# A change to a kernel

A Trainium2 kernel in raw Bass. Each change is traced through the code before it is run; then its result is given, and at the end why.

## The inputs

From the reference program:

~~~python
kernel_name = 'mk_gnn_preln_d4_gnn_r8_69f7ee'
~~~

The reference program's inputs, by name, type and shape:

~~~text
x: float32 [12500, 64]
src: int32 [200000]
dst: int32 [200000]
edge_attr_16: float32 [200000, 16]
edge_type_8: int32 [200000]
edge_weight: float32 [200000]
edge_weight1: float32 [200000, 1]
node_type_4: int32 [12500]
L0_gnn_Wk: float32 [4, 64, 64]
L0_gnn_Wq: float32 [4, 64, 64]
L0_gnn_Wv: float32 [4, 64, 64]
L0_gnn_Wa: float32 [4, 64, 64]
L0_gnn_rel_att: float32 [4, 8, 16, 16]
L0_gnn_rel_msg: float32 [4, 8, 16, 16]
L0_gnn_rel_pri: float32 [4, 8]
L1_gnn_Wa: float32 [64, 64]
L1_gnn_att_w: float32 [128, 1]
L1_gnn_Wg: float32 [64, 64]
L1_gnn_gate_w: float32 [192, 1]
L2_gnn_coeff: float32 [64, 4]
L3_gnn_W1: float32 [144, 64]
L3_gnn_b1: float32 [64]
L3_gnn_W2: float32 [144, 64]
L3_gnn_b2: float32 [64]
L3_gnn_W3: float32 [144, 64]
L3_gnn_b3: float32 [64]
~~~

## The kernel

This version passes the check below. Parts that the changes do not touch are left out, as marked.

~~~python
from contextlib import ExitStack
import numpy as np
import concourse.bass as bass
from concourse import mybir
ALU = mybir.AluOpType
ACT = mybir.ActivationFunctionType
AX = mybir.AxisListType.X
F32 = mybir.dt.float32
BF16 = mybir.dt.bfloat16
F16 = mybir.dt.float16
I32 = mybir.dt.int32
U32 = mybir.dt.uint32
P = 128
N = 12500
E = 200000
D = 64
H = 4
# ... lines 18 to 21 left out
T = -(-N // P)
# ... lines 23 to 25 left out
CN = 46
J = -(-E // (P * CN)) * CN
NCN = J // CN
C = 23
NC = J // C
# ... lines 31 to 34 left out
C1 = C + 1
HF = D // 2
GRP = 14
assert T % GRP == 0
GROUPS = T // GRP
LNG = 8
LNGS = -(-T // LNG)
HOT = GROUPS * P // 2
# ... lines 43 to 45 left out
RING = 28
STEP = 4
SHARE = 5
assert STAT <= P and J % STEP == 0 and RING % STEP == 0
# ... lines 50 to 52 left out
ROUND = float(3 * 2 ** 22)
R0 = D + 2 * H
R1 = D + 3 + D
R3 = D + ED
G1 = 2 * D + 2
K17 = D + ED + 1
BATCH = 3
UNIT = 8
ARENA = 25600
# ... lines 62 to 67 stand in the diff
def wait(eng, sem, value):
    if isinstance(value, int) and value <= 0:
        return
    eng.wait_ge(sem, value)
    if not isinstance(value, int) and eng is CARRIER.get("sync"):
        eng.sem_inc(CARRIER["passed"], 1)
CARRIER = {}
# ... lines 75 to 81 left out
def sl(i, scale, offset, size):
    start = i * scale + offset
    return slice(start, start + size) if isinstance(start, int) else bass.ds(start, size)
class Gnn:
    pass
def bc(ap, shape):
    return ap.to_broadcast(shape)
def alloc(nc, ctx):
    g = Gnn()
    def sb(name, shape, dt=F32):
        return ctx.enter_context(nc.sbuf_tensor(name, shape, dt))
    def dram(name, shape, dt=F32):
        return nc.dram_tensor(name, shape, dt, kind="Internal").ap()
# ... lines 95 to 104 stand in the diff
    g.end_i = sb("end_i", [P, T], I32)
    g.deg = sb("deg", [P, T])
    g.onehot_type = sb("types", [P, T, NT])
    g.ident = sb("ident", [P, P])
    g.allT = sb("allT", [P, P])
    g.penT = sb("penT", [P, P])
    g.iota = sb("iota", [P, P])
    g.iota_b = sb("iota_b", [P, P], BF16)
    g.Wkv = sb("Wkv", [P, 2, P])
    g.Wq = sb("Wq", [P, 2, D])
    g.Wout = sb("Wout", [P, NT * D])
    g.Wrel = sb("Wrel", [P, ET, P])
    g.W1 = sb("W1", [P, 132])
    g.w2row = sb("w2row", [P, D])
    g.a2row = sb("a2row", [P, D])
    g.spread_poly = sb("spread_poly", [P, GRP * D])
    g.Wz = sb("Wz", [P, 3, D])
    g.Wt = sb("Wt", [P, 3, D])
    g.E17 = sb("E17", [P, T, ED + 1])
# ... lines 124 to 126 left out
    def new_pool_sem(name):
        made.append(ctx.enter_context(nc.semaphore(f"pool{len(made)}_{name}")))
# ... lines 129 to 138 left out
    g.tab3 = dram("tab3", [NP, D])
# ... lines 140 to 144 left out
def new_sem(nc, ctx, name):
    handle = ctx.enter_context(nc.semaphore(name))
# ... lines 147 to 158 left out
def view(g, at, *shape, dt=F32):
    n = int(np.prod(shape))
    if dt in (BF16, F16):
        ap = g.arena[:, at:at + -(-n // 2)].bitcast(dt)[:, 0:n]
        end = at + -(-n // 2)
    else:
        ap = g.arena[:, at:at + n]
        end = at + n
        if dt != F32:
            ap = ap.bitcast(dt)
    assert end <= ARENA, end
    if len(shape) == 2:
        ap = ap.rearrange("p (a b) -> p a b", b=shape[1])
# ... lines 172 to 177 stand in the diff
    return flat[first * J:last * J].rearrange("(p j) -> p j", j=J)
NORM_OPS = 8
def norm_buffers(g, at):
    xs, at = view(g, at, GRP, D)
    mean, at = view(g, at, GRP)
    var, at = view(g, at, GRP)
    return (xs, mean, var), at
def norm_cols(nc, dve, g, i, bufs, s_n, s_root):
    v = nc.vector
    xs, mean, var = bufs
    cols, full = sl(i, GRP, 0, GRP), [P, GRP, D]
# ... lines 189 to 191 left out
    v.tensor_reduce(mean, xs, AX, ALU.add).then_inc(s_n, 1)
    done(2)
    v.tensor_tensor(g.H[:, cols, :], g.X[:, cols, :], mean.unsqueeze(2).to_broadcast(full), ALU.subtract)\
# ... lines 195 to 198 left out
    v.tensor_reduce(var, xs, AX, ALU.add).then_inc(s_n, 1)
# ... lines 200 to 204 left out
    v.scalar_tensor_tensor(out=g.H[:, cols, :], in0=g.H[:, cols, :], scalar=0.0,
                           in1=var.unsqueeze(2).to_broadcast(full), op0=ALU.max, op1=ALU.mult).then_inc(s_n, 1)
# ... lines 207 to 209 left out
def first_phase(nc, ctx, g, a):
    sem = lambda n: new_sem(nc, ctx, "fp_" + n)
    s_pad, s_din, s_xin, s_ein, s_w, s_wlate, s_wconv, s_zero = map(sem, (
        "pad", "dst_in", "x_in", "edges_in", "weights_in", "late_weights_in", "conv_weights_in", "zeroed"))
    s_const, s_dst, s_prep, s_diff, s_oh, s_samp, s_less, s_taken, s_seg = map(sem, (
        "const", "dst_stored", "search_prepared", "differences", "row_steps", "row_samples", "less", "samples_taken", "segments"))
    s_att, s_attT, s_rel, s_wrel, s_late, s_lv, s_all = map(sem, (
        "att_turned", "att_copied", "att_multiplied", "relations", "late_products", "late_copied", "flags"))
    s_n, s_root, s_hm, s_tr, s_ht, s_kv, s_kvc, s_q, s_tab, s_tca, s_qdone = map(sem, (
        "norm", "root", "masked", "turned", "turned_copied", "kv", "kv_copied", "q_copied", "tab", "tab_copied", "q_stored"))
    s_start, s_look, s_d, s_one = map(sem, ("starts", "ends_stored", "d", "types"))
# ... lines 221 to 240 left out
    at = 0
    q, at = view(g, at, T, D)
    sq = q
    hm, at = view(g, at, GROUP, NT * D)
    ht, kv, tb = ([None] * 2 for _ in range(3))
    tb[0], at = view(g, at, 2, ET, 2 * D)
    ht[0], at = view(g, at, 4 * P)
    for b in range(2):
        kv[b], at = view(g, at, 2 * P)
    zeros, at = view(g, at, J)
    prev, at = view(g, at, 1, dt=I32)
    ty, at = view(g, at, T, dt=I32)
    tyf, at = view(g, at, T)
    ht[1], _ = view(g, at, 4 * P)
    att, at = view(g, at, ET, D)
    pri, at = view(g, at, ET)
    waT, at = view(g, at, 2 * D)
    vecs, at = view(g, at, 8)
    a2cols, at = view(g, at, P)
    steps_at = at
    steps, at = view(g, at, PART * PARTS, dt=BF16)
    attT, _ = view(g, at, ET, D)
    iota_i, at = view(g, at, PART, dt=I32)
    iota_h, at = view(g, at, PART, dt=F16)
# ... lines 265 to 267 left out
    begin_i, at = view(g, at, PARTS, dt=I32)
    begin, at = view(g, at, PARTS)
    heads, at = view(g, at, 1)
    limits, at = view(g, at, PARTS)
    bits, at = view(g, at, SEGS, dt=I32)
    samp, at = view(g, at, 2, S1, dt=BF16)
    delta, at = view(g, at, 2, S1, dt=BF16)
    dm, at = view(g, at, P)
    dm_b, at = view(g, at, P, dt=BF16)
    node_i, at = view(g, at, T1, dt=I32)
    node, at = view(g, at, T1)
    row, at = view(g, at, T1)
    inner_seg, at = view(g, at, T1)
    seg_i, at = view(g, at, T1, dt=I32)
    position, at = view(g, at, T1)
    part_i, at = view(g, at, 1, dt=I32)
    part, at = view(g, at, 1)
    look, at = view(g, at, 1, dt=I32)
    f, at = view(g, at, 8)
# ... lines 287 to 293 left out
    src, idx8 = g.src[:, :], g.spread[:, :].bitcast(I32)
# ... lines 295 to 299 left out
    with ExitStack() as inner:
        bank = lambda n: inner.enter_context(nc.psum_tensor("fp_" + n, [P, 512], F32))
        ps_t = bank("turn")
# ... lines 303 to 310 left out
        def _(sp):
# ... lines 312 to 334 left out
            for rows, width in ((g.rows0, R0), (g.rows1, R1), (g.rows3, R3), (g.rows3b, D)):
                sp.dma_start(rows[EP:EP + P, :], zeros[:, 0:width]).then_inc(s_zero, 16)
                sp.dma_start(rows[EP + P:EP + P + 1, :], zeros[0:1, 0:width]).then_inc(s_zero, 16)
            def blank(piece):
                sp.dma_start(blanks[:, piece, :], zeros.unsqueeze(1).to_broadcast([P, 2, J])).then_inc(s_zero, 16)
# ... lines 340 to 373 left out
        def _(pool):
            pool.memset(g.ident[:, :], 0.0).then_inc(s_const, 1)
            pool.iota(iota_i, pattern=[[1, PART]], base=0, channel_multiplier=0).then_inc(s_const, 1)
            pool.iota(begin_i, pattern=[[PART, PARTS]], base=0, channel_multiplier=0).then_inc(s_const, 1)
            pool.iota(node_i, pattern=[[1, T1]], base=0, channel_multiplier=T).then_inc(s_const, 1)
            pool.iota(part_i, pattern=[[0, 1]], base=0, channel_multiplier=1).then_inc(s_const, 1)
            pool.wait_ge(s_const, 5)
            pool.affine_select(out=g.ident[:, :], in_=g.ident[:, :], compare_op=ALU.not_equal, fill=1.0,
                               base=0, pattern=[[-1, P]], channel_multiplier=1).then_inc(s_const, 1)
            pool.wait_ge(s_const, 6)
            pool.affine_select(out=dm, in_=g.ident[:, :], compare_op=ALU.not_equal, fill=-1.0,
                               base=1, pattern=[[-1, P]], channel_multiplier=1).then_inc(s_const, 1)
# ... lines 386 to 404 left out
        def _(act):
# ... lines 406 to 435 left out
            def copy_turned(i, y):
                act.wait_ge(s_tr, i * PER + (y + 1))
                wait(act, s_kv, i * PER + (y - 1))
                nc.scalar.copy(ht[y % 2], ps_t[:, :]).then_inc(s_ht, 1)
            def copy_kv(i, y):
# ... lines 441 to 443 left out
                nc.scalar.copy(kv[b], ps_k[b][:, 0:2 * P]).then_inc(s_kvc, 1)
# ... lines 445 to 473 left out
        def _(pe):
# ... lines 475 to 479 left out
            for n, ts in enumerate(RUNS):
                wait(pe, s_less, n - 1)
                for slot, t in enumerate(ts):
                    rows = steps[:, t:t + (P - 1) * T + 1:T]
# ... lines 484 to 494 left out
            def turn(i, y):
                if y % PER == 0:
                    pe.wait_ge(s_hm, i + (1 + y // PER))
                wait(pe, s_ht, i * PER + y)
                for z in range(2):
                    for k in range(2):
                        to = (2 * z + k) * P
                        ins = nc.tensor.transpose(ps_t[:, to:to + P], hm[:, 2 * (y % PER) + z, 2 * k * D:2 * k * D + 2 * D],
                                                  g.ident[:, :])
                ins.then_inc(s_tr, 1)
            def project(i, y):
                b = y % 2
                pe.wait_ge(s_ht, i * PER + (y + 1))
# ... lines 508 to 551 left out
            nc.tensor.transpose(ps_w[0:D, P:P + D], g.W1[0:D, 0:D], g.ident[0:D, 0:D]).then_inc(s_late, 1)
# ... lines 553 to 557 left out
        def _(dve):
# ... lines 559 to 568 left out
            v.memset(g.pre[96:P, LAST:J], 0.0).then_inc(s_pad, 1)
# ... lines 570 to 598 left out
            def count_less(n):
                ts = RUNS[n]
                v.tensor_reduce(inner_seg[:, ts[0]:ts[-1] + 1], less[n % 2][:, 0:len(ts), :], AX, ALU.add).then_inc(s_taken, 1)
            for n, ts in enumerate(RUNS):
# ... lines 603 to 606 left out
                v.tensor_tensor(less[n % 2][:, 0:k, :], samples[n % 2][:, 0:k, 0:SEGS],
                                node[:, ts[0]:ts[-1] + 1].unsqueeze(2).to_broadcast([P, k, SEGS]), ALU.is_lt).then_inc(s_less, 1)
# ... lines 609 to 619 left out
            v.tensor_scalar(row, row, float(J), None, ALU.mult).then_inc(s_d, 1)
# ... lines 621 to 623 left out
            def norm_sum(n, ts):
                v.tensor_reduce(mean[:, ts], g.X[:, ts, :], AX, ALU.add).then_inc(s_n, 1)
# ... lines 626 to 632 left out
            def norm_var(n, ts):
# ... lines 634 to 636 left out
                v.tensor_reduce(var[:, ts], sq[:, ts, :], AX, ALU.add).then_inc(s_n, 1)
# ... lines 638 to 648 left out
            def body(i, n):
                wait(dve, s_tr, i * PER)
# ... lines 651 to 682 left out
            v.tensor_tensor(g.keep[:, 1:J], dst[:, 1:J], dst[:, 0:J - 1], ALU.is_equal).then_inc(s_all, 1)
# ... lines 684 to 686 left out
            v.tensor_reduce(f[:, 7:8], g.keep[:, :], AX, ALU.min).then_inc(s_all, 1)
# ... lines 688 to 693 left out
            v.tensor_tensor(window_l, window, node.unsqueeze(2).to_broadcast([P, T1, SEG]), ALU.is_lt).then_inc(s_d, 1)
            dve.wait_ge(s_d, 5)
            v.tensor_reduce(inner_seg, window_l, AX, ALU.add).then_inc(s_d, 1)
# ... lines 697 to 699 left out
            v.tensor_tensor(g.deg[:, :], position[:, 1:T1], position[:, 0:T], ALU.subtract).then_inc(s_d, 1)
            v.tensor_scalar(node, node, float(EP), None, ALU.add)
            v.tensor_scalar(ends, position[:, 1:T1], 1.0 + EP, None, ALU.subtract).then_inc(s_d, 1)
# ... lines 703 to 705 left out
            v.tensor_tensor(start, position[:, 0:T], node[:, 0:T], ALU.subtract).then_inc(s_d, 1)
# ... lines 707 to 711 left out
            v.tensor_scalar(g.end_i[:, :], ends, float(EP), None, ALU.add).then_inc(s_start, 1)
# ... lines 713 to 717 left out
            v.tensor_scalar(f[:, 1:2], part, float(J), float(J), ALU.mult, ALU.add)
# ... lines 719 to 721 left out
            v.tensor_tensor(f[:, 4:5], f[:, 0:1], f[:, 2:3], ALU.subtract).then_inc(s_d, 1)
            dve.wait_ge(s_d, 13)
            v.tensor_tensor(f[:, 5:6], f[:, 3:4], g.keep[:, 0:1], ALU.mult).then_inc(s_d, 1)
# ... lines 725 to 729 left out
            v.tensor_copy(g.allT[:, :], ps_w[:, 0:P]).then_inc(s_all, 1)
            v.tensor_copy(a2cols[0:D, :], vecs[0:D, 1:2].to_broadcast([D, P]))
            v.tensor_copy(waT[0:D, 0:D], ps_w[0:D, P:P + D])
            v.tensor_copy(waT[0:D, D:2 * D], ps_w[0:D, P:P + D]).then_inc(s_lv, 1)
            dve.wait_ge(s_all, 5)
            v.tensor_scalar(g.penT[:, :], g.allT[:, :], 1.0, BIG, ALU.subtract, ALU.mult)
            dve.wait_ge(s_late, 2)
# ... lines 737 to 747 stand in the diff
                .then_inc(s_gath[b], 16)
def store_rows(eng, i, b, rows, width, out, s_rows, s_stored):
    wait(eng, s_rows, i * 2 + (b + 1))
    dest = rows[0:EP, :].rearrange("(p j) f -> p j f", p=P)[:, sl(i, 2 * C, b * C, C), 0:width]
    eng.dma_start(dest, out[b]).then_inc(s_stored[b], 16)
def to_psum(nc, act, copies, s_flags):
    for to, of in copies:
        ins = nc.scalar.copy(to, of)
    ins.then_inc(s_flags, 1)
def attention_edges_phase(nc, ctx, g):
    sem = lambda n: new_sem(nc, ctx, "ae_" + n)
    s_init, s_qt, s_qe, s_prod, s_score, s_max, s_diff, s_args, s_exp, s_half, s_second, s_wtd, s_rows = map(sem, (
        "init", "q_taken", "q_spread", "products", "scores", "maxima", "diffs", "exp_args", "exps", "first_half",
        "second_exps", "weighted", "rows"))
    s_qin, s_st, s_copied, s_chained, s_cm, s_qc = map(sem, ("q_in", "stored", "copied", "chained", "carried", "q_carried"))
    s_gath = [pool_sem(g, f"gathered{b}") for b in range(2)]
    s_first = pool_sem(g, "first")
    s_flags, s_den = sem("flags"), sem("weights")
    at = 0
# ... lines 767 to 769 left out
    qin, at = view(g, at, C, D)
    out, at = view(g, at, C, R0)
    qt, at = view(g, at, D, C1)
    mix, at = view(g, at, D, C1)
    a_, at = view(g, at, C, H)
    args_flat, at = view(g, at, 2 * C1 * H)
    args = args_flat.rearrange("p (a b h) -> p a b h", a=2, h=H)
    wts, at = view(g, at, C, H)
    ends, at = view(g, at, 2, 2 * H)
# ... lines 779 to 781 left out
    with nc.psum_tensor("ae_keep", [P, HF * C1], F32) as keep, nc.psum_tensor("ae_work", [P, HF * C1], F32) as work, \
            nc.psum_tensor("ae_prob", [P, C, H], F32) as prob_t, nc.Block() as block:
        prob = prob_t[:, :, :]
        keeps = keep[:, :].rearrange("p (f j) -> p f j", j=C1)
# ... lines 786 to 793 left out
        def _(sp):
# ... lines 795 to 800 left out
            wait(sp, s_copied, NC)
            sp.dma_start(dest[:, (NC - 1) * C:NC * C, 0:R0], out).then_inc(s_st, 16)
            wait(sp, s_st, 16 * NC)
        @block.scalar
        def _(act):
            def take(c):
                cols = slice(c * C, c * C + C)
                wait(act, s_prod, 2 * c)
                nc.scalar.copy(keeps[:, :, 1:C1], g.keep[:, cols].unsqueeze(1).to_broadcast([P, HF, C])).then_inc(s_flags, 1)
                act.wait_ge(s_qin, 16 * (c + 1))
                nc.scalar.copy(qt[:, :, 1:C1], qin.rearrange("p j f -> p f j")).then_inc(s_qt, 1)
# ... lines 812 to 817 left out
            for c in range(NC):
# ... lines 819 to 826 left out
                act.wait_ge(s_rows, c + 1)
                nc.scalar.copy(mix[:, :, 0], mix[:, :, C]).then_inc(s_chained, 1)
                nc.scalar.copy(out[:, :, 0:D].rearrange("p j f -> p f j"), mix[:, :, 1:C1]).then_inc(s_copied, 1)
        @block.vector
        def _(dve):
# ... lines 832 to 843 left out
            for c in range(NC):
# ... lines 845 to 851 left out
                for x in range(2):
# ... lines 853 to 858 left out
                    if x == 0:
                        dve.wait_ge(s_gath[b], (c // 2 + 1) * 16 * C)
# ... lines 861 to 878 left out
                v.tensor_tensor(args[:, 1, 1:C1], a_, out[:, :, D + H:R0], ALU.subtract).then_inc(s_diff, 1)
# ... lines 880 to 886 left out
                v.tensor_tensor(mix[:, :, 1:C1].rearrange("p (h d) j -> p j h d", h=H),
                                kv[:, :, D:2 * D].rearrange("p j (h d) -> p j h d", h=H),
                                prob.unsqueeze(3).to_broadcast([P, C, H, HS]), ALU.mult).then_inc(s_wtd, 1)
                dve.wait_ge(s_den, c + 1)
                dve.wait_ge(s_wtd, c + 1)
                for x in range(2):
# ... lines 893 to 901 left out
                    ins.then_inc(s_rows if x else s_half, 1)
                dve.wait_ge(s_rows, c + 1)
    return out
def carry_phase(nc, ctx, g, tag, rows, width, last, soft, peak=None):
    sem = lambda n: new_sem(nc, ctx, tag + "_" + n)
    s_v, s_pe, s_a, s_put = map(sem, ("v", "pe", "a", "put"))
    s_row = pool_sem(g, "fixed_rows")
    at = ARENA - 13 * (P + 2)
    bufs = []
    for _ in range(11):
        x, at = view(g, at, P + 1)
        bufs.append(x)
    rep, carry_m, carry_s, decay, own, own_s, back_m, back_s, top, row_rep, peak_carry = bufs
    row, _ = view(g, ARENA - 13 * (P + 2) - 140, width)
    with nc.psum_tensor(tag + "_t", [P, 512], F32) as ps, nc.psum_tensor(tag + "_b", [P, 512], F32) as pb, \
# ... lines 917 to 920 left out
        def _(pool):
# ... lines 922 to 925 left out
            pool.indirect_dma_start(out=rows, out_offset=fix, in_=row, in_offset=None).then_inc(s_row, 16)
# ... lines 927 to 936 left out
        def _(pe):
# ... lines 938 to 940 left out
            if group2:
                k0, k = group2
                nc.tensor.transpose(ps[0:k, 2 * P:3 * P], last[:, k0:k0 + k], g.ident[:, :]).then_inc(s_pe, 1)
            else:
                nc.tensor.transpose(ps[0:count, 2 * P:3 * P], last[:, 0:count], g.ident[:, :]).then_inc(s_pe, 1)
# ... lines 946 to 952 left out
        def _(act):
            act.wait_ge(s_v, 6)
            nc.scalar.activation(decay[0:count, 0:P], decay[0:count, 0:P], ACT.Exp)
            nc.scalar.activation(own[0:count, 0:P], own[0:count, 0:P], ACT.Exp).then_inc(s_a, 1)
# ... lines 957 to 960 left out
        def _(dve):
# ... lines 962 to 983 left out
            v.tensor_tensor(own_s[0:count, 0:P], ps[0:count, 0:P], own[0:count, 0:P], ALU.mult).then_inc(s_v, 1)
# ... lines 985 to 994 left out
            v.tensor_tensor(back_m[:, 0:count], pb[:, 0:count], top[:, 0:count], ALU.subtract).then_inc(s_v, 1)
# ... lines 996 to 1005 left out
def attention_end_phase(nc, ctx, g, agg):
    sem = lambda n: new_sem(nc, ctx, "ao_" + n)
    s_v, s_msg, s_tr, s_ht, s_mm, s_x = map(sem, ("v", "messages", "turned", "turned_copied", "multiplied", "x"))
    s_sel, s_half, s_upd = map(sem, ("selected", "halves", "updates"))
    s_n, s_root, s_dot, s_s2 = map(sem, ("norm", "root", "dots", "s2"))
    s_hmm, s_rows, s_gate, s_tabd = map(sem, ("h_multiplied", "table_rows", "gate", "tabd"))
    s_tab = [sem(f"tab{b}") for b in range(2)]
    s_end = [pool_sem(g, f"ends{n}") for n in range(GROUPS)]
# ... lines 1014 to 1016 left out
    at = T * R0
    sel, at = view(g, at, GRP, NT * D)
    ht, rows, msg = ([None] * 2 for _ in range(3))
    for b in range(2):
        ht[b], at = view(g, at, 4, P)
        rows[b], at = view(g, at, GRP, W)
        msg[b], at = view(g, at, GRP, D)
    den, at = view(g, at, GRP, H)
    upd, at = view(g, at, GRP, D)
    dots, at = view(g, at, GRP, D)
    norm, at = norm_buffers(g, at)
# ... lines 1028 to 1036 left out
    with ExitStack() as inner:
        bank = lambda n: inner.enter_context(nc.psum_tensor("ao_" + n, [P, 512], F32))
        ps_t = [bank(f"t{b}") for b in range(2)]
        ps_o = [[bank(f"o{b}{z}") for z in range(2)] for b in range(2)]
# ... lines 1041 to 1155 left out
        def _(pe):
            def turn(n, pair, ys):
                wait(pe, s_ht, n - 1)
                for slot, y in enumerate(ys):
                    ins = nc.tensor.transpose(ps_t[n % 2][:, slot * P:slot * P + P], pair(y), g.ident[:, :])
                ins.then_inc(s_tr, 1)
# ... lines 1162 to 1200 left out
def turn_pairs(pe, act, i, turn, multiply, copy, s_ready, s_tr, s_ht, s_mm, free=False):
# ... lines 1202 to 1220 left out
def gated_edges_phase(nc, ctx, g):
    sem = lambda n: new_sem(nc, ctx, "ge_" + n)
    s_init, s_x, s_max, s_diff, s_args, s_exp, s_wtd, s_rows = map(sem, (
# ... lines 1224 to 1226 left out
    s_gath = [pool_sem(g, f"gathered{b}") for b in range(2)]
    at = 0
    rin = [None] * 2
    for b in range(2):
        rin[b], at = view(g, at, C, G1)
    out, at = view(g, at, C, R1)
    peak, at = view(g, at, D, C1)
    mix, at = view(g, at, D, C1)
    e, at = view(g, at, C)
    u, at = view(g, at, C)
    args, at = view(g, at, 2, C1)
    wts, at = view(g, at, C)
    ends, at = view(g, at, 2, 3)
# ... lines 1240 to 1242 left out
    fv, at = view(g, at, 1)
    dest = g.rows1[0:EP, :].rearrange("(p j) f -> p j f", p=P)
    with nc.psum_tensor("ge_pen", [P, HF * C1], F32) as pen_flat, nc.psum_tensor("ge_decay", [P, HF * C1], F32) as decay_flat, \
            nc.psum_tensor("ge_small", [P, 2, C], F32) as few, nc.Block() as block:
        pens = pen_flat[:, :].rearrange("p (f j) -> p f j", j=C1)
        decays = decay_flat[:, :].rearrange("p (f j) -> p f j", j=C1)
        pen, decay = pens[:, 0, 1:C1], decays[:, 0, 1:C1]
        pre, prob = few[:, 0, :], few[:, 1, :]
# ... lines 1251 to 1349 left out
def gated_end_phase(nc, ctx, g, a, agg):
    sem = lambda n: new_sem(nc, ctx, "po_" + n)
    s_v, s_a, s_n, s_root, s_g, s_gsum = map(sem, ("v", "a", "norm", "root", "g", "g_sums"))
    s_pad, s_load, s_tabd, s_sin, s_w, s_prep = map(sem, ("pad", "load", "tabd", "spread_in", "w", "prepared"))
    s_scan, s_d, s_hot, s_hot_lo, s_stat, s_cnt = map(sem, ("spread", "data", "hot", "hot_lo", "stationary", "counted"))
    s_piece, s_left = sem("pieces"), sem("left")
# ... lines 1356 to 1363 left out
    at = T * R1
    prod, at = view(g, at, GRP, D)
    rden, at = view(g, at, GRP)
    deg1, at = view(g, at, GRP)
    mean, at = view(g, at, GRP)
    gate, at = view(g, at, GRP)
    norm, at = norm_buffers(g, at)
    early = at
    at = early
    hi, at = view(g, at, J)
    lo, at = view(g, at, J, dt=BF16)
    w6, at = view(g, at, J)
    iota_hi, at = view(g, at, HOT, dt=F16)
    iota_lo, at = view(g, at, LOW, CN, dt=BF16)
    second, at = view(g, at, D)
    mask, at = view(g, at, GRP)
    fv, at = view(g, at, 1)
    one, at = view(g, at, 1)
# ... lines 1382 to 1386 left out
    quot, at = view(g, 0, J)
    near_q, at = view(g, at, J)
    assert at <= early
    ring, at = view(g, 0, RING, HOT, dt=BF16)
    hot_lo, piece, left = ([None] * 2 for _ in range(3))
    for b in range(2):
        hot_lo[b], at = view(g, at, LOW, CN, dt=BF16)
        piece[b], at = view(g, at, PIECES, CN, dt=BF16)
        left[b], at = view(g, at, 3, CN)
    second_wide, at = view(g, at, 2 * P, CN, dt=BF16)
    assert at <= early
    flat = g.H[:, :, :].rearrange("p t f -> p (t f)")
    wide = [flat[:, 0:P * CN].bitcast(BF16).rearrange("p (a c) -> p a c", c=CN), second_wide]
    stat = [[wide[b][:, x * P:x * P + STAT, :].rearrange("p (a l) c -> p a l c", l=GRP) for x in range(2)] for b in range(2)]
    assert P * CN <= T * D
    at = 0
    u_sb, at = view(g, at, GROUPS, P)
# ... lines 1404 to 1412 left out
    with ExitStack() as inner:
        bank = lambda n: inner.enter_context(nc.psum_tensor("po_" + n, [P, 512], F32))
        ps_u = inner.enter_context(nc.psum_tensor("po_u", [P, 2, 512], F32))
# ... lines 1416 to 1468 left out
        def _(act):
# ... lines 1470 to 1473 left out
            def pieces(c, i):
# ... lines 1475 to 1480 left out
                else:
                    act.wait_ge(s_left, 2 * c + i)
                    ins = nc.scalar.copy(piece[b][:, 3 * i:3 * i + 3, :], left[i - 1][:, :, :])
                ins.then_inc(s_piece, 1)
# ... lines 1485 to 1488 left out
            def near(m):
# ... lines 1490 to 1511 left out
            nc.scalar.copy(u_sb[0:STAT, 1:GROUPS:2, 1:P:2], u_of(0)[:, 4:GROUPS, :]).then_inc(s_u, 1)
# ... lines 1513 to 1534 left out
        def _(pe):
            for c in range(NCN):
                pe.wait_ge(s_stat, c + 1)
                for j in range(CN):
# ... lines 1539 to 1541 left out
                    else:
                        pe.wait_ge(s_hot, n + 1 - n // SHARE)
# ... lines 1544 to 1556 left out
        def _(dve):
# ... lines 1558 to 1561 left out
            def body(i):
# ... lines 1563 to 1594 left out
                v.tensor_reduce(gs[:, cols], g.H[:, cols, :], AX, ALU.add).then_inc(s_gsum, 1)
            for i in range(GROUPS):
                body(i)
            v.tensor_scalar(quot, g.src[:, :], 1.0 / LOW, 0.5 / LOW - 0.5, ALU.mult, ALU.add).then_inc(s_prep, 1)
# ... lines 1599 to 1601 left out
            v.tensor_copy(iota_lo, g.iota[:, 0:LOW].unsqueeze(2).to_broadcast([P, LOW, CN])).then_inc(s_prep, 1)
            dve.wait_ge(s_prep, 2)
            v.tensor_scalar(near_q, quot, ROUND, None, ALU.add).then_inc(s_prep, 1)
            dve.wait_ge(s_prep, 3)
            v.tensor_scalar(hi, near_q, ROUND, None, ALU.subtract).then_inc(s_prep, 1)
# ... lines 1607 to 1618 left out
            v.tensor_tensor(g.spread_poly[0:STAT, :].rearrange("p (l f) -> p l f", f=D),
                            mask[0:STAT, :].unsqueeze(2).to_broadcast([STAT, GRP, D]),
                            second[0:STAT, :].unsqueeze(1).to_broadcast([STAT, GRP, D]), ALU.mult).then_inc(s_prep, 1)
            def lows(c):
                wait(dve, s_stat, c - 1)
                cols = slice(c * CN, c * CN + CN)
                v.tensor_tensor(hot_lo[c % 2], iota_lo, lo[:, cols].unsqueeze(1).to_broadcast([P, LOW, CN]),
                                ALU.is_equal).then_inc(s_hot_lo, 1)
            def leave(c, i):
                b, cols = c % 2, slice(c * CN, c * CN + CN)
                dve.wait_ge(s_piece, 3 * c + i)
                if i == 1:
                    for k in range(3):
                        ins = v.tensor_tensor(left[0][:, k, :], data[k][:, cols], piece[b][:, k, :], ALU.subtract)
                else:
                    ins = v.tensor_tensor(left[1], left[0], piece[b][:, 3:6, :], ALU.subtract)
                ins.then_inc(s_left, 1)
            def stationary(c):
# ... lines 1637 to 1639 left out
                dve.wait_ge(s_piece, 3 * c + 3)
# ... lines 1641 to 1645 left out
            def hot(n):
# ... lines 1647 to 1650 left out
                v.tensor_scalar(ring[:, n % RING, :], iota_hi, hi[:, n:n + 1], None, ALU.is_equal).then_inc(s_hot, 1)
# ... lines 1652 to 1689 left out
            v.tensor_copy(u_sb[0:STAT, 0:GROUPS:2, 1:P:2], u_of(1)[:, 3:GROUPS, :]).then_inc(s_u, 1)
            def centre(n):
# ... lines 1692 to 1698 left out
                v.tensor_reduce(mu[:, tiles], x, AX, ALU.add).then_inc(s_mean, 1)
# ... lines 1700 to 1704 left out
            def spread_of(n):
# ... lines 1706 to 1708 left out
                v.tensor_reduce(var[:, tiles], sq[n % 2][:, 0:k, :], AX, ALU.add).then_inc(s_g, 1)
# ... lines 1710 to 1721 left out
def units_of(sizes):
# ... lines 1723 to 1727 left out
    assert first == T
    return units
def conv_layer(nc, ctx, g, a, k, out_rows):
    sem = lambda n: new_sem(nc, ctx, f"cv{k}_" + n)
    s_init, s_flags, s_rows = map(sem, ("init", "flags", "rows"))
    s_in, s_copied, s_st, s_chained = map(sem, ("taken", "copied", "stored", "chained"))
    s_scaled, s_tr, s_ht, s_mm, s_z = map(sem, ("scaled", "turned", "turned_copied", "multiplied", "z"))
    s_last, s_chain, s_back, s_put, s_degs, s_zx = map(sem, ("last_turned", "chain", "carry_back", "put", "degs", "zx"))
    s_ctr, s_cht, s_cmm, s_sum, s_relu, s_out = map(sem, (
        "rows_turned", "rows_copied", "rows_multiplied", "summed", "relu", "out"))
    s_ea = [sem(f"attrs{b}") for b in range(2)]
# ... lines 1739 to 1744 stand in the diff
    s_end = [pool_sem(g, f"ends{n}") for n in range(len(units))]
    width = R3 if k == 0 else D
    table_rows = g.rows3 if k == 0 else g.rows3b
    K_Z = D if k == 0 else K17
    K_T = K17 if k == 0 else D
    at = 0
    rin, ea, hd = ([None] * 2 for _ in range(3))
    for b in range(2):
        rin[b], at = view(g, at, C, D)
    rows, at = view(g, at, C, width)
    for b in range(2):
        ea[b], at = view(g, at, C, ED)
    chain, at = view(g, at, width, C1)
    z, at = view(g, at, T, D)
    turned = UNIT * P // (2 if paired else 1)
    for b in range(2):
        hd[b], at = view(g, at, K17)
    ht = [None] * ring
    for b in range(ring):
# ... lines 1764 to 1785 stand in the diff
            pool.wait_ge(s_put, 1)
            pool.indirect_dma_start(out=table_rows, out_offset=fix, in_=row, in_offset=None).then_inc(s_row, 16)
            pool.wait_ge(s_row, 32)
            pool.wait_ge(s_last, 1)
            for n, tiles in enumerate(units):
                for t in tiles:
                    ends = bass.IndirectOffsetOnAxis(ap=g.end_i[:, t:t + 1].bitcast(U32), axis=0)
                    pool.indirect_dma_start(out=cat[:, t, 0:width], out_offset=None, in_=table_rows, in_offset=ends)\
                        .then_inc(s_end[n], 16)
        @block.sync
        def _(sp):
            def load_attrs(c):
                b = c % 2
                cols = slice(c * C, c * C + C)
# ... lines 1800 to 1812 left out
            for c in range(NC):
                wait(sp, s_in, c + 1)
# ... lines 1815 to 1817 left out
                sp.dma_start(dest[:, c * C:c * C + C, :], rows).then_inc(s_st, 16)
# ... lines 1819 to 1839 left out
        @block.scalar
        def _(act):
            def take(c):
                b, cols = c % 2, slice(c * C, c * C + C)
                act.wait_ge(s_init, 2)
                wait(act, s_rows, c)
                nc.scalar.copy(keeps[:, :, 1:C1], g.keep[:, cols].unsqueeze(1).to_broadcast([P, HF, C])).then_inc(s_flags, 1)
# ... lines 1847 to 1853 stand in the diff
                nc.scalar.copy(chain[:, 0:D, 1:C1], rin[b].rearrange("p j f -> p f j")).then_inc(s_in, 1)
            def give(c):
                act.wait_ge(s_rows, c + 1)
                wait(act, s_st, 16 * c)
                nc.scalar.copy(rows.rearrange("p j f -> p f j"), chain[:, :, 1:C1]).then_inc(s_copied, 1)
            def scale(t):
                b = t % 2
                wait(act, s_tr, t - 1)
                ins = nc.scalar.activation(hd[b][:, 0:D], g.H[:, t, :], ACT.Copy, scale=g.deg[:, t:t + 1])
                if k:
                    ins = nc.scalar.copy(hd[b][:, D:K17], g.E17[:, t, :])
                ins.then_inc(s_scaled, 1)
            def copy_turned(t):
# ... lines 1867 to 1877 stand in the diff
                for t in range(c * BATCH, min(c * BATCH + BATCH, T)):
                    if t + 1 < T:
                        scale(t + 1)
                    copy_turned(t)
                    if t:
                        copy_z(t - 1)
                if c * BATCH < T <= c * BATCH + BATCH:
# ... lines 1885 to 1891 left out
            depth = P if paired else K_T
            for q, tiles in enumerate(units):
                n = len(tiles) * P // (2 if paired else 1)
                act.wait_ge(s_ctr, q + 1)
                wait(act, s_cmm, q - ring + 1)
                nc.scalar.copy(ht[q % ring][0:depth, 0:n], ps_t[q % ring][0:depth, 0:n]).then_inc(s_cht, 1)
                if q and k < 2:
                    relu(q - 1)
            if k < 2:
                relu(len(units) - 1)
        @block.tensor
        def _(pe):
            def turn(t):
# ... lines 1905 to 1920 stand in the diff
            pe.wait_ge(s_chain, 2)
            nc.tensor.transpose(ps_t[1][:, 0:width], carry[0:width, 0:P], g.ident[0:width, 0:width]).then_inc(s_back, 1)
            pe.wait_ge(s_z, T)
            pe.wait_ge(s_put, 1)
            if k == 0:
                pe.wait_ge(s_degs, 1)
            def turn_rows(q):
                tiles = units[q]
                pe.wait_ge(s_end[q], 16 * len(tiles))
                wait(pe, s_cht, q - ring + 1)
                if paired:
                    for x, t in enumerate(tiles[::2]):
                        ins = nc.tensor.transpose(ps_t[q % ring][:, x * P:x * P + P], cat[:, t:t + 2, :].rearrange("p a f -> p (a f)"),
                                                  g.ident[:, :])
                else:
                    for x, t in enumerate(tiles):
                        ins = nc.tensor.transpose(ps_t[q % ring][0:K_T, x * P:x * P + P], cat[:, t, :], g.ident[:, :])
                ins.then_inc(s_ctr, 1)
            def multiply_rows(q):
                pe.wait_ge(s_cht, q + 1)
                wait(pe, s_sum, q - ring + 1)
                if paired:
                    for x in range(len(units[q]) // 2):
                        ins = nc.tensor.matmul(ps_o[q % ring][:, x * P:x * P + P], ht[q % ring][:, x * P:x * P + P],
                                               g.Wkv[:, k - 1, :], start=True, stop=True)
                else:
                    for x in range(len(units[q])):
                        ins = nc.tensor.matmul(ps_o[q % ring][:, x * D:x * D + D], ht[q % ring][0:K_T, x * P:x * P + P],
                                               g.Wt[0:K_T, k, :], start=True, stop=True)
# ... lines 1950 to 1952 left out
            for q in range(ring - 1):
                turn_rows(q)
            for q in range(len(units)):
                if q + ring - 1 < len(units):
                    turn_rows(q + ring - 1)
                multiply_rows(q)
        @block.vector
        def _(dve):
            v = nc.vector
            if paired:
# ... lines 1963 to 1973 stand in the diff
                    f1 = min(f0 + HF, width)
                    part = flat[:, f0 * C1:f1 * C1]
                    ins = v.tensor_tensor_scan(out=part, data0=keep[:, 0:(f1 - f0) * C1], data1=part, initial=0.0,
                                               op0=ALU.mult, op1=ALU.add)
                ins.then_inc(s_rows, 1)
            dve.wait_ge(s_last, 1)
            v.tensor_tensor_scan(out=carry[0:width, 1:P + 1], data0=g.allT[0:width, :], data1=ps_t[0][0:width, 0:P],
                                 initial=0.0, op0=ALU.mult, op1=ALU.add).then_inc(s_chain, 1)
            if k == 0:
                dve.wait_ge(s_st, 16 * NC)
                v.tensor_copy(cat[:, :, K17 - 1], g.deg[:, :]).then_inc(s_degs, 1)
            dve.wait_ge(s_back, 1)
            dve.wait_ge(s_row, 16)
            v.tensor_tensor(row, row, ps_t[1][:, 0:width], ALU.add).then_inc(s_put, 1)
            dve.wait_ge(s_z, T)
# ... lines 1989 to 2000 left out
def graph_layers(nc, a, out):
    with ExitStack() as whole:
        g = alloc(nc, whole)
        CARRIER["sync"] = nc.sync
        CARRIER["passed"] = whole.enter_context(nc.semaphore("sync_passed"))
# ... lines 2006 to 2046 left out
~~~

## The check

Each version is built for the chip and then run in the instruction-level simulator with its race detector on. The run must end, and the outputs must be finite and agree with the reference within bounds. A version can fail by a data race, a semaphore race, a deadlock, NaN or inf, wrong values, a read of memory that it has not written, or a refusal by the build. The simulator fills memory that was never written with NaN and refuses most reads of bytes that still belong to an earlier tile. The race detector takes semaphore waits and drains, with what follows from them, as order. Queue order serves between TensorE's matmuls and transposes, except in the row-tile case below; on another engine it does not order a compute instruction's write after an earlier compute instruction's read, whatever the distance. It also counts as data races, when nothing orders them, two engines on one PSUM bank and 32-partition quadrant, reads included; two matmuls from different row tiles of one tiling mode into one bank and quadrant; and two Pool instructions in which different Q7 cores both read or both write the same 16 partitions, the cores being counted from each operand's start partition. A wait on an engine's compute instruction covers its earlier compute instructions. Most reads of SBUF or PSUM bytes last written under another tensor's name are refused, padding included.

## Change 1, to the kernel above

~~~diff
--- before.py
+++ after.py
@@ -62,6 +62,12 @@
 SEG = 32
 SEGS = -(-J // SEG)
 JP = SEGS * SEG
+OWN = 3
+POOLED = C - OWN
+FINE = 7
+COARSE = T // FINE
+HOTS = 4
+assert FINE * COARSE == T and FINE * D <= 512 and COARSE * P < 2 ** 11
 PART = 1569
 PARTS = 8
 assert PART * PARTS > P * T and 2 * (SEGS + 1) <= 512
@@ -95,10 +101,9 @@
     g.X = sb("X", [P, T, D])
     g.H = sb("Hn", [P, T, D])
     g.keep = sb("keep", [P, J])
-    g.pen = sb("pen", [P, J])
-    g.pre = sb("pre", [P, J])
+    g.edges = sb("edges", [P, 3 * J])
+    g.pen, g.pre, g.spread = (g.edges[:, x * J:x * J + J] for x in range(3))
     g.src = sb("src", [P, J], I32)
-    g.spread = sb("spread", [P, J])
     g.first = sb("first", [P, 1], I32)
     g.fix = sb("fix", [P, 1], I32)
     g.start_i = sb("start_i", [P, T], I32)
@@ -172,6 +177,16 @@
     if len(shape) == 3:
         ap = ap.rearrange("p (a b c) -> p a b c", b=shape[1], c=shape[2])
     return ap, end
+def edge_view(g, at, *shape, dt=F32):
+    n = int(np.prod(shape))
+    words = -(-n // 2) if dt in (BF16, F16) else n
+    assert at + words <= 3 * J, at
+    ap = g.edges[:, at:at + words]
+    if dt != F32:
+        ap = ap.bitcast(dt)[:, 0:n]
+    if len(shape) == 2:
+        ap = ap.rearrange("p (a b) -> p a b", b=shape[1])
+    return ap, at + words
 def kept_dst(g):
     return view(g, ARENA - JP, JP, dt=I32)[0]
 def rows_of(flat, first, last):
@@ -737,11 +752,11 @@
             v.tensor_copy(g.W1[:, 2 * D:2 * D + 1], ps_w[:, 256:257])
             v.tensor_copy(g.W1[:, 2 * D + 2:2 * D + 3], ps_w[:, 257:258])
             v.tensor_copy(g.a2row[:, :], ps_w[:, 260:260 + D])
-def gather_columns(pool, table, idx, rows, s_gath, s_rows):
+def gather_columns(pool, table, idx, rows, s_gath, s_rows, columns=C):
     for c in range(NC):
         b = c % 2
         wait(pool, s_rows, c - 1)
-        for j in range(C):
+        for j in range(columns):
             at = c * C + j
             pool.indirect_dma_start(out=rows[b][:, j, :], out_offset=None, in_=table,
                                     in_offset=bass.IndirectOffsetOnAxis(ap=idx[:, at:at + 1].bitcast(U32), axis=0))\
@@ -1739,6 +1754,8 @@
     s_gath = [pool_sem(g, f"gathered{b}") for b in range(2)]
     s_row = pool_sem(g, "fixed_rows")
     s_blank, s_pair = sem("pair_blank"), sem("pair_in")
+    s_code, s_piece, s_left, s_wide, s_hot, s_col, s_masked, s_own = map(sem, (
+        "codes", "pieces", "left", "codes_turned", "hot", "own_multiplied", "own_masked", "own_rows"))
     paired = k > 0
     units = units_of([UNIT] * 11 + [4, 4, 2])
     ring = 3 if paired else 2
@@ -1764,22 +1781,49 @@
         ht[b], at = view(g, at, turned)
     carry, at = view(g, at, P + 1)
     row, at = view(g, at, width)
-    cat, at = view(g, at, T, K_T)
+    cat, _ = view(g, at, T, K_T)
+    piece = [None] * 3
+    for x in range(3):
+        piece[x], at = view(g, at, T, D, dt=BF16)
+    hot = [None] * HOTS
+    near = 0
+    for b in range(HOTS):
+        hot[b], near = edge_view(g, near, COARSE, P, dt=BF16)
+    coarse, near = edge_view(g, near, NC, OWN)
+    fine, near = edge_view(g, near, NC, OWN)
+    code, near = edge_view(g, near, COARSE)
+    code_i, near = edge_view(g, near, COARSE, dt=I32)
+    masked, near = edge_view(g, near, FINE, D)
+    coarse_flat, fine_flat = (x.rearrange("p c k -> p (c k)") for x in (coarse, fine))
+    OWNED = NC * OWN
+    PIECE_ORDER = [(x, s - x) for s in range(GROUPS + 2) for x in range(3) if 0 <= s - x < GROUPS]
+    LEFT_ORDER = [(x, s - x) for s in range(GROUPS + 1) for x in range(2) if 0 <= s - x < GROUPS]
+    def piece_turn(x, n):
+        return PIECE_ORDER.index((x, n))
+    def left_turn(x, n):
+        return LEFT_ORDER.index((x - 1, n))
     last = rows[:, C - 1, :]
     dest = table_rows[0:EP, :].rearrange("(p j) f -> p j f", p=P)
     flat = a["edge_attr_16"]
     attrs = flat[0:(P - 1) * J, :].rearrange("(p j) f -> p j f", j=J)
     last_attrs = flat[(P - 1) * J:E, :].rearrange("(p j) f -> p j f", j=LAST)
     with ExitStack() as inner:
-        bank = lambda n, w=512: inner.enter_context(nc.psum_tensor(f"cv{k}_{n}", [P, w], F32))
-        keep = bank("keep", HF * C1)
-        keeps = keep[:, :].rearrange("p (f j) -> p f j", j=C1)
-        ps_t = [bank(f"t{b}", turned) for b in range(ring)]
-        ps_o = [bank(f"o{b}") for b in range(ring)]
+        banks = inner.enter_context(nc.psum_tensor(f"cv{k}_banks", [P, 8 * 512], F32))
+        bank = lambda n, w=512: banks[:, n * 512:n * 512 + w]
+        keep = bank(0, HF * C1)
+        keeps = keep.rearrange("p (f j) -> p f j", j=C1)
+        own = [bank(2 + b, FINE * D) for b in range(2)]
+        wide = [banks[:, 4 * 512 + b * P:4 * 512 + b * P + P] for b in range(HOTS)]
+        ps_u = [banks[:, 5 * 512 + b * P:5 * 512 + b * P + P] for b in range(2)]
+        ps_z = [banks[:, 6 * 512 + b * D:6 * 512 + b * D + D] for b in range(2)]
+        ps_t = [bank(b * (turned // 512), turned) for b in range(ring)]
+        ps_o = [bank(ring * (turned // 512) + b) for b in range(ring)]
         block = inner.enter_context(nc.Block())
         @block.gpsimd
         def _(pool):
-            gather_columns(pool, g.tab3, g.src, rin, s_gath, s_in)
+            if k == 0:
+                pool.iota(code_i, pattern=[[1, COARSE]], base=0, channel_multiplier=COARSE).then_inc(s_code, 1)
+            gather_columns(pool, g.tab3, g.src, rin, s_gath, s_in, columns=POOLED)
             fix = bass.IndirectOffsetOnAxis(ap=g.fix[:, 0:1].bitcast(U32), axis=0)
             pool.wait_ge(s_st, 16 * NC)
             pool.indirect_dma_start(out=row, out_offset=None, in_=table_rows, in_offset=fix).then_inc(s_row, 16)
@@ -1847,7 +1891,8 @@
                 if c:
                     nc.scalar.copy(chain[:, :, 0], chain[:, :, C]).then_inc(s_chained, 1)
                     act.wait_ge(s_chained, c)
-                act.wait_ge(s_gath[b], (c // 2 + 1) * 16 * C)
+                act.wait_ge(s_gath[b], (c // 2 + 1) * 16 * POOLED)
+                act.wait_ge(s_own, (c + 1) * OWN)
                 if k == 0:
                     act.wait_ge(s_ea[b], 16 * sum(2 + (LAST > x * C) for x in range(b, c + 1, 2)))
                     nc.scalar.copy(chain[:, D:R3, 1:C1], ea[b].rearrange("p j f -> p f j"))
@@ -1867,11 +1912,18 @@
                 b = t % 2
                 act.wait_ge(s_tr, t + 1)
                 wait(act, s_mm, t - 1)
-                nc.scalar.copy(ht[b][0:K_Z, 0:P], ps_t[b][0:K_Z, 0:P]).then_inc(s_ht, 1)
+                nc.scalar.copy(ht[b][0:K_Z, 0:P], ps_u[b][0:K_Z, :]).then_inc(s_ht, 1)
             def copy_z(t):
                 b = t % 2
                 act.wait_ge(s_mm, t + 1)
-                nc.scalar.copy(z[:, t, :], ps_o[b][:, 0:D]).then_inc(s_z, 1)
+                nc.scalar.copy(z[:, t, :], ps_z[b]).then_inc(s_z, 1)
+            def piece_of(x, n):
+                cols = slice(n * GRP, n * GRP + GRP)
+                if x:
+                    act.wait_ge(s_left, left_turn(x, n) + 1)
+                nc.scalar.copy(piece[x][:, cols, :], (z if x else g.H)[:, cols, :]).then_inc(s_piece, 1)
+            for x, n in PIECE_ORDER:
+                piece_of(x, n)
             scale(0)
             for c in range(NC):
                 take(c)
@@ -1905,16 +1957,42 @@
                 b = t % 2
                 pe.wait_ge(s_scaled, t + 1)
                 wait(pe, s_ht, t - 1)
-                nc.tensor.transpose(ps_t[b][0:K_Z, 0:P], hd[b][:, 0:K_Z], g.ident[:, :]).then_inc(s_tr, 1)
+                nc.tensor.transpose(ps_u[b][0:K_Z, :], hd[b][:, 0:K_Z], g.ident[:, :]).then_inc(s_tr, 1)
+            def own_terms(c):
+                for t in range(c * BATCH, min(c * BATCH + BATCH, T)):
+                    b = t % 2
+                    if t + 1 < T:
+                        turn(t + 1)
+                    pe.wait_ge(s_ht, t + 1)
+                    wait(pe, s_z, t - 1)
+                    nc.tensor.matmul(ps_z[b], ht[b][0:K_Z, 0:P], g.Wz[0:K_Z, k, :], start=True, stop=True)\
+                      .then_inc(s_mm, 1)
+            def widen(n):
+                wait(pe, s_hot, n - HOTS + 1)
+                nc.tensor.transpose(wide[n % HOTS], coarse_flat[:, n:n + 1].to_broadcast([P, P]), g.ident[:, :]).then_inc(s_wide, 1)
+            def own_column(n):
+                pe.wait_ge(s_hot, n + 1)
+                wait(pe, s_masked, n - 1)
+                for q in range(COARSE):
+                    for x in range(3):
+                        ins = nc.tensor.matmul(own[n % 2], hot[n % HOTS][:, q, :],
+                                               piece[x][:, q * FINE:q * FINE + FINE, :].rearrange("p a f -> p (a f)"),
+                                               start=(q == 0 and x == 0), stop=(q == COARSE - 1 and x == 2))
+                ins.then_inc(s_col, 1)
+            if k == 0:
+                pe.wait_ge(s_code, 5)
+            for n in range(HOTS):
+                widen(n)
             turn(0)
-            for t in range(T):
-                b = t % 2
-                if t + 1 < T:
-                    turn(t + 1)
-                pe.wait_ge(s_ht, t + 1)
-                wait(pe, s_z, t - 1)
-                nc.tensor.matmul(ps_o[b][:, 0:D], ht[b][0:K_Z, 0:P], g.Wz[0:K_Z, k, :], start=True, stop=True)\
-                  .then_inc(s_mm, 1)
+            pe.wait_ge(s_piece, len(PIECE_ORDER))
+            for c in range(NC):
+                for i in range(OWN):
+                    n = c * OWN + i
+                    own_column(n)
+                    if n + HOTS < OWNED:
+                        widen(n + HOTS)
+                    if c and i == 1:
+                        own_terms(c - 1)
             pe.wait_ge(s_copied, NC)
             pe.wait_ge(s_ht, T)
             nc.tensor.transpose(ps_t[0][0:width, 0:P], last, g.ident[:, :]).then_inc(s_last, 1)
@@ -1963,11 +2041,53 @@
                 v.memset(g.Wkv[:, k - 1, :], 0.0).then_inc(s_blank, 1)
             for b in range(2):
                 v.memset(ea[b], 0.0)
+            if k == 0:
+                columns = g.src[:, :].rearrange("p (c j) -> p c j", j=C)[:, :, POOLED:C]
+                v.tensor_scalar(coarse, columns, 1.0 / FINE, 0.5 / FINE - 0.5, ALU.mult, ALU.add).then_inc(s_code, 1)
+                dve.wait_ge(s_code, 2)
+                v.tensor_copy(code, code_i)
+                v.tensor_scalar(coarse, coarse, ROUND, None, ALU.add).then_inc(s_code, 1)
+                dve.wait_ge(s_code, 3)
+                v.tensor_scalar(coarse, coarse, ROUND, None, ALU.subtract).then_inc(s_code, 1)
+                dve.wait_ge(s_code, 4)
+                v.scalar_tensor_tensor(out=fine, in0=coarse, scalar=float(-FINE), in1=columns, op0=ALU.mult, op1=ALU.add)\
+                 .then_inc(s_code, 1)
+                dve.wait_ge(s_code, 5)
             v.memset(carry[:, 0:1], 0.0).then_inc(s_chain, 1)
             v.memset(chain[:, :, 0], 0.0).then_inc(s_init, 1)
             v.memset(keeps[:, :, 0], 0.0).then_inc(s_init, 1)
+            def leave(x, n):
+                cols = slice(n * GRP, n * GRP + GRP)
+                dve.wait_ge(s_piece, piece_turn(x, n) + 1)
+                v.tensor_tensor(z[:, cols, :], (z if x else g.H)[:, cols, :], piece[x][:, cols, :], ALU.subtract)\
+                 .then_inc(s_left, 1)
+            def one_hot(n):
+                dve.wait_ge(s_wide, n + 1)
+                wait(dve, s_col, n - HOTS + 1)
+                v.tensor_tensor(hot[n % HOTS], wide[n % HOTS].unsqueeze(1).to_broadcast([P, COARSE, P]),
+                                code.unsqueeze(2).to_broadcast([P, COARSE, P]), ALU.is_equal).then_inc(s_hot, 1)
+            def own_row(n):
+                c, i = divmod(n, OWN)
+                dve.wait_ge(s_col, n + 1)
+                wait(dve, s_own, n)
+                v.scalar_tensor_tensor(out=masked, in0=g.iota[:, 0:FINE].unsqueeze(2).to_broadcast([P, FINE, D]),
+                                       scalar=fine_flat[:, n:n + 1], in1=own[n % 2].rearrange("p (a f) -> p a f", f=D),
+                                       op0=ALU.is_equal, op1=ALU.mult).then_inc(s_masked, 1)
+                dve.wait_ge(s_masked, n + 1)
+                wait(dve, s_in, c - 1)
+                v.tensor_reduce(rin[c % 2][:, POOLED + i, :], masked.rearrange("p a f -> p f a"), AX, ALU.add).then_inc(s_own, 1)
+            LEAD = HOTS - 1
+            for n in range(LEAD):
+                one_hot(n)
+            for x, n in LEFT_ORDER:
+                leave(x, n)
             flat = chain.rearrange("p f j -> p (f j)")
             for c in range(NC):
+                for i in range(OWN):
+                    n = c * OWN + i
+                    if n + LEAD < OWNED:
+                        one_hot(n + LEAD)
+                    own_row(n)
                 dve.wait_ge(s_flags, c + 1)
                 dve.wait_ge(s_in, c + 1)
                 for f0 in range(0, width, HF):
~~~

### Trace

1. Hunks in order.
- Constants: OWN=3, POOLED=20, FINE=7, COARSE=14, HOTS=4.
- alloc: `pen`, `pre`, `spread` become thirds of one tensor `edges` [P, 3J].
- `edge_view`: views into `g.edges`.
- `gather_columns` gains `columns`.
- conv_layer: eight new semaphores.
- `piece[0..2]` overlay `cat` in the arena; `hot`, `coarse`, `fine`, `code`, `code_i`, `masked` lie in `edges`; PSUM becomes one tensor `banks` cut into `keep`, `own`, `wide`, `ps_u`, `ps_z`, `ps_t`, `ps_o`; Pool iota; gathers of 20 columns.
- `take`: waits on `s_gath` with POOLED and on `s_own`.
- ScalarE: copies from `ps_u`, `ps_z`; `piece_of`.
- TensorE: `turn` writes `ps_u`; `own_terms`, `widen`, `own_column`.
- VectorE: codes, `leave`, `one_hot`, `own_row`.

2. Numbers. T=98. J = ceil(200000/5888)·46 = 34·46 = 1564. NC=68, OWNED=204, GROUPS=7, HF·C1 = 32·24 = 768. The assert holds: 7·14 = 98, 448 ≤ 512, 1792 < 2048.

3. Space. `edges` has 4692 words, the same SBUF total as before. Its use: 4·896 + 204 + 204 + 14 + 14 + 448 = 4468 ≤ 4692.
Arena for k=0: `ea` needs ED; the name `edge_attr_16` and `K17` give ED=16, width 80, K17=81. rin 2944, rows 1840, ea 736, chain 1920, z 6272, hd 162, ht 2048, carry 129, row 80 sum to 16131. Pieces add 3·3136 = 9408, ending at 25539 words (102156 bytes) against 25600 (102400 bytes). It fits by 244 bytes. For k>0 the width is 64 and ht takes 1536, so the total is smaller.

4. PSUM map. `keep` columns 0–767: banks 0–1. `own[0]`, `own[1]`: banks 2, 3. `wide[b]` starts at 2048 + 128b, so all four lie in bank 4. `ps_u[0]`, `ps_u[1]` start at 2560 and 2688, both in bank 5. `ps_z[0]`, `ps_z[1]` start at 3072 and 3136, both in bank 6. Before the change `ps_t[b]` and `ps_o[b]` were separate PSUM tensors, one for each b. The Trainium skill, "PSUM — Partial Sum Buffer", states that two engines on one bank and quadrant collide even when they touch disjoint columns, so guards must go by bank rather than by address. Each shared bank is tested next.

5. Bank 4: is `one_hot(0)` ordered against `widen(1..3)`? TensorE runs `for n in range(HOTS): widen(n)`. The wait there is `wait(pe, s_hot, n - HOTS + 1)`, with values −3, −2, −1, 0, and `wait` returns at once for values ≤ 0. The four transposes issue back to back, each writing all 128 partitions of bank 4. VectorE `one_hot(0)` does `dve.wait_ge(s_wide, 1)`; its `wait(dve, s_col, -3)` is skipped. It then reads `wide[0]`. That wait covers `widen(0)` only. Between the code waits and `one_hot(0)` VectorE has only three memsets. So the read of bank 4 has no order with the TensorE writes of `wide[1]`, `wide[2]`, `wide[3]`: those do not wait on `s_hot`, and the read does not wait for them. `one_hot(1)` (s_wide ≥ 2) is likewise unordered with `widen(2)` and `widen(3)`. This is a bank conflict in all four quadrants, whatever the timing.

6. The same bank in the steady loop. For n=100, TensorE runs `own_column(100)` (s_hot ≥ 101), then `widen(104)` (s_hot ≥ 101) into `wide[0]`. VectorE may then be in `one_hot(101)`, `(102)` or `(103)`, reading `wide[1..3]`. The address reuse is covered, since `one_hot(100)` has finished; the bank is not. The last `widen` is 203, issued at n=199, unordered with `one_hot(200..202)`.

7. Bank 5. `turn(t+1)` waits `s_ht ≥ t`, which covers copies up to t−1. `copy_turned(t)` waits `s_tr ≥ t+1` and reads `ps_u[t % 2]` while TensorE writes `ps_u[(t+1) % 2]`. For t=0, `turn(1)` has its `s_ht` wait skipped and runs beside `copy_turned(0)`. With separate tensors this was a sound double buffer; in one bank it is a second conflict on partitions below K_Z.

8. Bank 6. Matmul t waits `s_ht ≥ t+1` and `s_z ≥ t−1`. ScalarE issues `copy_turned(t)` before `copy_z(t-1)`, so `s_ht ≥ t+1` does not cover `copy_z(t-1)`. That copy reads `ps_z[(t-1) % 2]` while the matmul writes the other half of bank 6: a third conflict.

9. Banks 2–3. `own_column(n)` waits `s_masked ≥ n−1`, so the reader of `own[n % 2]` from n−2 is done. `own_row(n)` waits `s_col ≥ n+1`. The two buffers are separate banks, and 448 columns fit one. `start` is set only at q=0, x=0. These lines close it.

10. `s_code`. Pool's iota and the first `tensor_scalar` each add 1; `wait_ge(s_code, 2)` needs both, because the third increment stands behind that wait. TensorE's wait for 5 needs all five increments. `code` is copied before the instruction that raises the count to 3, so that wait covers it. No ambiguity arises.

11. Deadlock? ScalarE `piece_of(1,0)` waits `s_left ≥ 1`; `leave(0,0)` waits `s_piece ≥ 1`, behind `one_hot(0..2)`, which need only the first widens. In the loop, `one_hot(n+3)` waits `s_col ≥ n` and `s_wide ≥ n+4`; `widen(n+3)` follows `own_column(n−1)`. `take(c)` needs column 3c+2, which TensorE issues after `own_terms(c−1)`; that needs ScalarE's batch c−1, printed in the loop over c after `take`. The lines between are left out. The batches end at c=32, inside the loop's range of c−1 up to 66. No cycle shows in the printed lines.

12. SBUF orders. `masked`: `wait(dve, s_own, n)` puts the write after the previous reduce. `rin[c % 2]` columns 20–22: `wait(dve, s_in, c - 1)` covers `take(c−2)`. `hot`: `s_col ≥ n−3` frees the slot. `z` as scratch: `leave(1,n)` waits for the piece that read it; `copy_z(0)` depends through `s_mm` on TensorE passing `s_hot ≥ 5`, raised by VectorE after all `leave` calls. All views in `edges` carry one tensor name and are written before their first read at k=0.

13. Operands. `one_hot` and `own_row` each take one PSUM tensor input. `widen` feeds a step-0 broadcast into a transpose; the Trainium skill does not say whether the build accepts that, which leaves a small chance of refusal. The later reuse of banks 0–5 by `ps_t` and `ps_o` comes long after step 5.

14. Weighing. Space, counts and semaphores hold on the printed lines. Three PSUM banks are shared between TensorE and a reader with waits sized for addresses only. The first met is bank 4 at the start of conv layer 0, `one_hot(0)` against `widen(1..3)`, unordered on every schedule; banks 5 and 6 follow at `own_terms(0)`. A build refusal is possible but unsupported by any printed line. The forecast is a data race reported as a PSUM bank conflict.

Verdict before the run: it fails with a data race (chance of passing: 3 in 100).

### Result

The version failed with a data race.

~~~text
PsumBankConflict: PSUM bank conflict (core 0): DVE READ(cv0_banks) and the earlier PE WRITE(cv0_banks) both use PSUM bank 4, partitions 0-31, and nothing orders them: the earlier instruction is PE instruction #4455 and engine DVE is only synchronized with PE instructions through #4452.
Prior Instruction I-37679 :  PE Matmult out=[dt.float32@cv0_banks_set+2432:[[4096, 128], [1, 128]]] in=[dt.float32@ident_set:[[128, 128], [1, 128]], dt.float32@edges_set+3587:[[4692, 128], [0, 128]]] start_tensor_calc=True stop_tensor_calc=True is_transpose=True tile_size=(128, 128) tile_position=(0, 0)  update:S[cv0_codes_turned]++1
Current Instruction I-47912 : DVE TensorTensor wait:S[cv0_codes_turned]>=1 out=[dt.bfloat16@edges_set:[[9384, 128], [1, 1792]]] in=[dt.float32@cv0_banks_set+2048:[[4096, 128], [0, 14], [1, 128]], dt.float32@edges_set+3992:[[4692, 128], [1, 14], [0, 128]]] op=AluOpType.is_equal  update:S[cv0_hot]++1
~~~

## Trying a fix

Step 5 found it: the message's VectorE read of `wide[0]` at 2048 and TensorE's write of `wide[3]` at 2432 (2048 + 3·128) share bank 4. Each shared bank must alternate writer and reader; steps 7 and 8 give the same slip in banks 5 and 6, mended too.

~~~diff
--- before.py
+++ after.py
@@ -1957,5 +1957,5 @@
                 b = t % 2
                 pe.wait_ge(s_scaled, t + 1)
-                wait(pe, s_ht, t - 1)
+                wait(pe, s_ht, t)
                 nc.tensor.transpose(ps_u[b][0:K_Z, :], hd[b][:, 0:K_Z], g.ident[:, :]).then_inc(s_tr, 1)
             def own_terms(c):
@@ -1965,9 +1965,9 @@
                         turn(t + 1)
                     pe.wait_ge(s_ht, t + 1)
-                    wait(pe, s_z, t - 1)
+                    wait(pe, s_z, t)
                     nc.tensor.matmul(ps_z[b], ht[b][0:K_Z, 0:P], g.Wz[0:K_Z, k, :], start=True, stop=True)\
                       .then_inc(s_mm, 1)
             def widen(n):
-                wait(pe, s_hot, n - HOTS + 1)
+                wait(pe, s_hot, n)
                 nc.tensor.transpose(wide[n % HOTS], coarse_flat[:, n:n + 1].to_broadcast([P, P]), g.ident[:, :]).then_inc(s_wide, 1)
             def own_column(n):
~~~

Each write now waits for the preceding read of its bank, and each read already waits for its write. The new risk is deadlock: `widen(n + 4)` needs `one_hot(n + 3)`, which needs only `own_column(n - 1)` and `widen(n + 3)`; `copy_turned(t)` and `copy_z(t - 1)` need no later TensorE write. No space changes. Left-out lines or a fault hidden until now remain the main doubt, so a pass is likely but not certain. Chance of passing: 85 in 100.

The patched version passed the check.

The run confirms that the new waits in banks 4, 5 and 6 leave no reported race or deadlock; no run tested the three alone, and the patched version was not run on a chip. The patch cures the fault. It gives up the overlap of a TensorE write to one slot with a read of another slot of the same bank, which the rule does not allow. The forecast's "needs only" is false: `one_hot(n + 3)` also stands behind `own_row(n - 1)`. Bank 7, unused, could take alternate `wide` slots.

## Why change 1 failed

The deciding rule stands in the Trainium skill, "PSUM — Partial Sum Buffer": two engines on one bank and quadrant collide even on disjoint columns. The earlier `conv_layer` had no `wide`, and its `ps_t[b]` and `ps_o[b]` were separate PSUM tensors.

A chip would be harmed wherever the accesses overlap in time: that page reports a collision error, status 1004, and wrong data for the reader.

The trace in hindsight. Step 5 decided it, resting on the offsets of step 4. Step 6 is false in part. `own_column(100)` also waits `s_masked` ≥ 99, which covers `own_row(98)` and the `one_hot(101)` before it, so `widen(104)` is unordered only with `one_hot(102)` and `one_hot(103)`; likewise `widen(203)` only with `one_hot(201)` and `one_hot(202)`. Step 3 took ED=16 from a name, since its definition is left out, and step 11 rested on left-out ScalarE lines. The result settles step 13's doubt: the build accepted the broadcast transpose, printed with `[0, 128]` in the message, and the space of step 3. The conflicts of steps 6, 7 and 8 were not reported by a run of their own; the patched version orders all of them and passed.

To carry over. When separate PSUM tensors are merged into one tensor and ring slots are cut from it by column, divide each slot's first and last column, counted in fp32 elements, by 512. Slots that share a bank and a 32-partition quadrant give no double buffering between two engines, so check that every access there waits for the other engine's previous one, including opening trips whose waits are skipped as zero or negative.
